# A change to a kernel

A Trainium2 kernel in raw Bass. Each change is traced through the code before it is run; then its result is given, and at the end why.

## The inputs

The reference program's inputs, by name, type and shape:

~~~text
x: float32 [16, 128, 512]
ctx_2048: float32 [16, 128, 512]
L0_xattn_Wq: float32 [512, 128]
L0_xattn_Wkv: float32 [1024, 128]
L0_xattn_Wout: float32 [128, 512]
L0_xattn_bout: float32 [128]
L0_ffn_w_gate: float32 [2048, 512]
L0_ffn_w_up: float32 [2048, 512]
L0_ffn_w_down: float32 [512, 2048]
L1_xattn_Wq: float32 [128, 128]
L1_xattn_bq: float32 [128]
L1_xattn_Wk: float32 [128, 128]
L1_xattn_bk: float32 [128]
L1_xattn_Wv: float32 [128, 128]
L1_xattn_bv: float32 [128]
L1_xattn_Wo: float32 [128, 128]
L1_xattn_bo: float32 [128]
L1_ffn_gate_weight: float32 [32, 512]
L1_ffn_gate_up_proj: float32 [32, 384, 512]
L1_ffn_down_proj: float32 [32, 512, 192]
L1_ffn_similarity: float32 [32, 32]
~~~

## The kernel

This version passes the check below. Parts that the changes do not touch are left out, as marked.

~~~python
import concourse.bass as bass
from concourse import mybir
from contextlib import ExitStack
F32 = mybir.dt.float32
F16 = mybir.dt.float16
BF16 = mybir.dt.bfloat16
U32 = mybir.dt.uint32
I32 = mybir.dt.int32
ACT = mybir.ActivationFunctionType
ALU = mybir.AluOpType
AX = mybir.AxisListType
P = 128
B, S, D = 16, 128, 512
KD = D // P
# ... lines 15 to 17 left out
FF = 2048
NC_ = FF // P
E, TOPK, SEL = 32, 8, 4
SB = 3
CAP = SB * P
# ... lines 23 to 25 left out
Q_EPS = 1e-5
MAGIC = 12582912.0
WS = 64.0
# ... lines 29 to 31 left out
        last = nc.tensor.matmul(out, a, b, start=start and n == 0, stop=stop and n == len(pairs) - 1)
    return last
def layer_norm_scales(nc, tag, stats, mv, rstd):
    with ExitStack() as ctx:
        veps = ctx.enter_context(nc.sbuf_tensor(tag + "veps", [P, B], F32))
        root = ctx.enter_context(nc.sbuf_tensor(tag + "root", [P, B], F32))
        t = ctx.enter_context(nc.sbuf_tensor(tag + "newton", [P, B], F32))
        step = ctx.enter_context(nc.semaphore(tag + "ln_step"))
        rooted = ctx.enter_context(nc.semaphore(tag + "ln_rooted"))
        block = ctx.enter_context(nc.Block())
        @block.vector
        def _(dve):
            for b in range(B):
                dve.bn_aggr(mv[:, b, :], stats[:, b, :]).then_inc(step, 1)
            dve.wait_ge(step, B)
            dve.tensor_scalar(veps[:, :], mv[:, :, 1], LN_EPS, None, ALU.add).then_inc(step, 1)
            dve.wait_ge(rooted, 1)
            dve.reciprocal(rstd[:, :], root[:, :]).then_inc(step, 1)
            dve.wait_ge(step, B + 2)
            dve.tensor_tensor(t[:, :], rstd[:, :], rstd[:, :], ALU.mult).then_inc(step, 1)
            dve.wait_ge(step, B + 3)
            dve.tensor_tensor(t[:, :], t[:, :], veps[:, :], ALU.mult).then_inc(step, 1)
            dve.wait_ge(step, B + 4)
            dve.tensor_scalar(t[:, :], t[:, :], -0.5, 1.5, ALU.mult, ALU.add).then_inc(step, 1)
            dve.wait_ge(step, B + 5)
            dve.tensor_tensor(rstd[:, :], rstd[:, :], t[:, :], ALU.mult).then_inc(step, 1)
        @block.scalar
        def _(act):
            act.wait_ge(step, B + 1)
            act.activation(root[:, :], veps[:, :], ACT.Sqrt).then_inc(rooted, 1)
def split_weights(nc, tag, items):
    with ExitStack() as ctx:
        loaded = ctx.enter_context(nc.semaphore(tag + "w_loaded"))
        scaled = ctx.enter_context(nc.semaphore(tag + "w_scaled"))
        high = ctx.enter_context(nc.semaphore(tag + "w_high"))
        block = ctx.enter_context(nc.Block())
        @block.sync
        def _(sp):
            for src, raw, _, _ in items:
                sp.dma_start(raw, src).then_inc(loaded, 16)
            sp.wait_ge(loaded, 16 * len(items))
        @block.gpsimd
        def _(pool):
            pool.wait_ge(loaded, 16 * len(items))
            for _, raw, _, _ in items:
                pool.tensor_scalar(raw, raw, WS, None, ALU.mult).then_inc(scaled, 1)
        @block.scalar
        def _(act):
            for n, (_, raw, hi, _) in enumerate(items):
                act.wait_ge(scaled, n + 1)
                act.activation(hi, raw, ACT.Copy).then_inc(high, 1)
        @block.vector
        def _(dve):
            for n, (_, raw, hi, lo) in enumerate(items):
                dve.wait_ge(high, n + 1)
                dve.tensor_tensor(lo, raw, hi, ALU.subtract)
def prepare_attention(nc, tag, items, consts, ctx_load, pool_sets, vector_sets, stats, mv, rstd, x_in=None):
    with ExitStack() as ctx:
        sem = lambda n: ctx.enter_context(nc.semaphore(tag + n))
        veps, root, t = (ctx.enter_context(nc.sbuf_tensor(tag + n, [P, B], F32)) for n in ("veps", "root", "newton"))
        loaded, const_in, scaled, high = sem("w_loaded"), sem("consts_in"), sem("w_scaled"), sem("w_high")
        step, rooted, zeroed = sem("ln_step"), sem("ln_rooted"), sem("zeroed")
        x_loaded = [sem(f"x_loaded{q}") for q in range(4)] if x_in else []
        block = ctx.enter_context(nc.Block())
        @block.sync
        def _(sp):
            for src, raw, _, _ in items:
                sp.dma_start(raw, src).then_inc(loaded, 16)
            if x_in:
                x_d, x_all = x_in
                for q in range(4):
                    sp.dma_start(x_all[:, 4 * q:4 * q + 4, :], x_d[4 * q:4 * q + 4, :, :].rearrange("b p n -> p b n")).then_inc(x_loaded[q], 16)
            ctx_load(sp)
            for q in range(len(x_loaded)):
                sp.wait_ge(x_loaded[q], 16)
            sp.wait_ge(loaded, 16 * len(items))
        @block.gpsimd
        def _(pool):
            for place, value, _ in pool_sets[:2]:
                pool.memset(place, value).then_inc(zeroed, 1)
            pool.wait_ge(loaded, 16 * len(items))
            for _, raw, _, _ in items:
                pool.tensor_scalar(raw, raw, WS, None, ALU.mult).then_inc(scaled, 1)
            for place, value, _ in pool_sets[2:]:
                pool.memset(place, value).then_inc(zeroed, 1)
        @block.scalar
        def _(act):
            for place, src in consts:
                act.dma_start(place, src).then_inc(const_in, 16)
            if x_in:
                for n, (_, raw, hi, _) in enumerate(items):
                    act.wait_ge(scaled, n + 1)
                    act.activation(hi, raw, ACT.Copy).then_inc(high, 1)
            act.wait_ge(step, (2 * B if x_in else B) + 1)
            act.activation(root[:, :], veps[:, :], ACT.Sqrt).then_inc(rooted, 1)
            if not x_in:
                for n, (_, raw, hi, _) in enumerate(items):
                    act.wait_ge(scaled, n + 1)
                    act.activation(hi, raw, ACT.Copy).then_inc(high, 1)
            act.wait_ge(const_in, 16 * len(consts))
        @block.vector
        def _(dve):
            def lows():
# ... lines 135 to 149 left out
            dve.tensor_scalar(veps[:, :], mv[:, :, 1], LN_EPS, None, ALU.add).then_inc(step, 1)
# ... lines 151 to 153 left out
            dve.reciprocal(rstd[:, :], root[:, :]).then_inc(step, 1)
            dve.wait_ge(step, first + B + 2)
            dve.tensor_tensor(t[:, :], rstd[:, :], rstd[:, :], ALU.mult).then_inc(step, 1)
# ... lines 157 to 161 left out
            dve.tensor_tensor(rstd[:, :], rstd[:, :], t[:, :], ALU.mult).then_inc(step, 1)
# ... lines 163 to 167 left out
def clear(nc, semaphores):
    with nc.Block() as block:
        @block.gpsimd
        def _(pool):
            nc.clear_and_free_semaphores(semaphores)
# ... lines 173 to 176 left out
def need(eng, sem, count):
    if not isinstance(count, int) or count > 0:
        eng.wait_ge(sem, count)
# ... lines 180 to 185 left out
def over_batches(eng, turn):
    for q in range(2):
        turn((q, q))
    with eng.Fori(1, B // 2 - 1) as it:
        for q in range(2):
# ... lines 191 to 201 stand in the diff
    TILES = 12
    FIRST = 6
# ... lines 204 to 206 left out
    with ExitStack() as ctx:
        sb = lambda n, s, t: ctx.enter_context(nc.sbuf_tensor("a0_" + n, s, t))
        sem = lambda n: semaphores.append(nc.alloc_semaphore(name="a0_" + n)) or semaphores[-1]
        ps = lambda n, s: ctx.enter_context(nc.psum_tensor("a0_" + n, s, F32))
        wq_h, wq_l = sb("wq_h", [P, H * DH0], F16), sb("wq_l", [P, H * DH0], F16)
        wkv_h, wkv_l = sb("wkv_h", [P, 2 * H * DH0], F16), sb("wkv_l", [P, 2 * H * DH0], F16)
        wo = sb("wo", [P, KD, P], F32)
# ... lines 214 to 221 stand in the diff
        ch, cl = sb("ch", [P, D], F16), sb("cl", [P, D], F16)
        negmax = sb("negmax", [P, 2, 2, KD], F32)
# ... lines 224 to 230 stand in the diff
        heads_out = sb("heads_out", [P, 2, KD, D], F32)
        sums_d = nc.dram_tensor("a0_dram_sums", (HG, D), F32, kind="Internal").ap()
        inverse_d = nc.dram_tensor("a0_dram_inverse", (HG, D), F32, kind="Internal").ap()
        ps_max, ps_st, ps_o = ps("ps_max", [P, 2, D]), ps("ps_st", [P, 2, D]), ps("ps_o", [P, 2, D])
        ps_misc, ps_tr = ps("ps_misc", [P, D]), ps("ps_tr", [P, D])
        (ctx_loaded, normed, in_high, inputs_split, projected, evac_high, lows, v_out, max_scores, maxed, tposed, maxrow, rows_in, scores, exped,
         weighted, kept, added, summed, sums_kept, sums_out, compact_in, recip, inverse_out, inverse_in, normalised, out_proj, residual) = (
# ... lines 238 to 243 stand in the diff
        prepare_attention(
# ... lines 245 to 257 stand in the diff
        def _(sp):
            def load_context(n):
                need(sp, inputs_split, n)
                sp.dma_start(ctx_in[:, :], d["ctx"][n, :, :]).then_inc(ctx_loaded, 16)
            def place_maxima(v):
                sp.wait_ge(maxrow, v + 1)
                need(sp, scores, KD * (v - ROWS + 1))
                for i in range(2):
                    at = DH0 * i
                    sp.dma_start(row[at:at + 1, v % ROWS, :], max_rows[KD * i:KD * i + KD, v % 2, :]).then_inc(rows_in, 16)
            def compact_sums(g):
                sp.wait_ge(sums_kept, g + 1)
                need(sp, compact_in, 16 * g)
                for hh in range(HG):
                    at = P // HG * hh
                    sp.dma_start(sums_d[hh:hh + 1, :], sums[at:at + 1, :]).then_inc(sums_out, 16)
# ... lines 274 to 276 left out
            def spread_inverse(g):
                sp.wait_ge(recip, g + 1)
                need(sp, inverse_in, 16 * HG * g)
                sp.dma_start(inverse_d[:, :].rearrange("h (p n) -> (h p) n", n=N16), compact[:, :]).then_inc(inverse_out, 16)
                sp.wait_ge(inverse_out, 16 * (g + 1))
# ... lines 282 to 292 stand in the diff
                    compact_sums(g)
                if s % 8 == 7 and g >= 0:
                    spread_inverse(g)
                if s % STEPS == 15 and s // STEPS + 3 < B:
                    load_context(s // STEPS + 3)
            compact_sums(GROUPS - 1)
# ... lines 299 to 304 stand in the diff
            def split_inputs(n):
                need(pool, in_high, n + 1)
                need(pool, projected, TILES * n)
                pool.tensor_tensor(xl[:, :], xn[:, :], xh[:, :], ALU.subtract)
                pool.tensor_tensor(cl[:, :], ctx_in[:, :], ch[:, :], ALU.subtract).then_inc(inputs_split, 1)
            def add_up(s):
                v, j = s // KD, s % KD
# ... lines 312 to 320 stand in the diff
                    first = total
                pool.tensor_tensor(total, first, probs[:, s % RING, :, :], ALU.add).then_inc(added, 1)
# ... lines 323 to 330 left out
            for s in range(T):
# ... lines 332 to 334 left out
                if s % STEPS == 13 and s // STEPS + 2 < B:
                    split_inputs(s // STEPS + 2)
# ... lines 337 to 339 left out
        def _(pe):
            def project(n, t, bank):
# ... lines 342 to 350 left out
                block_products(nc, bank, pairs, True, True).then_inc(projected, 1)
            def max_products(i):
                n, u, t = i // STEPS, i % STEPS // KD, i % KD
                need(pe, maxed, i)
# ... lines 355 to 361 stand in the diff
                pe.wait_ge(maxed, KD * v + KD)
                need(pe, maxrow, v)
                need(pe, sums_kept, (v - 2) // 2)
                nc.tensor.transpose(ps_tr[0:2 * KD, 0:P], negmax[:, v % 2, :, :].rearrange("p i t -> p (i t)"), ident32[:, :]).then_inc(tposed, 1)
            def score_products(s):
                n, u, j, v = s // STEPS, s % STEPS // KD, s % KD, s // KD
                need(pe, exped, s)
# ... lines 369 to 376 stand in the diff
                last.then_inc(scores, 1)
            def weigh_values(s):
                n, u, j, v = s // STEPS, s % STEPS // KD, s % KD, s // KD
# ... lines 380 to 383 left out
                for half, rows in enumerate(HALVES):
                    h = 2 * u + half
                    last = nc.tensor.matmul(ps_o[rows, v % 2, :], values[:, n % 2, j, DH0 * h:DH0 * h + DH0], probs[:, s % RING, half, :],
                                            start=j == 0, stop=j == KD - 1)
                last.then_inc(weighted, 1)
            def sum_up(g):
                pe.wait_ge(added, 6 * g + 6)
                pe.wait_ge(maxrow, min(2 * g + 4, KD * B))
# ... lines 392 to 404 stand in the diff
                project(0, t, first_bank(t))
            for i in range(KD):
# ... lines 407 to 411 left out
            for s in range(T):
                n, r = s // STEPS, s % STEPS
# ... lines 414 to 426 left out
                if r >= TILES and n > 0:
# ... lines 428 to 430 left out
                        else:
                            pe.wait_ge(residual, n - 1)
# ... lines 433 to 438 stand in the diff
            for k in range(KD):
                project_out(B - 1, k)
        @block.scalar
        def _(act):
# ... lines 443 to 450 stand in the diff
            def input_highs(n):
                need(act, normed, n + 1)
                need(act, ctx_loaded, 16 * n + 16)
                need(act, projected, TILES * n)
                act.activation(xh[:, :], xn[:, :], ACT.Copy)
                act.activation(ch[:, :], ctx_in[:, :], ACT.Copy).then_inc(in_high, 1)
            def exponential(s):
                act.wait_ge(scores, s + 1)
                if s >= RING:
                    act.wait_ge(weighted, s - RING + 1)
                    act.wait_ge(added, added_by(s - RING))
                act.activation(probs[:, s % RING, :, :], ps_st[:, :, :], ACT.Exp).then_inc(exped, 1)
            def take_out(v):
                act.wait_ge(weighted, KD * v + KD)
                need(act, out_proj, v // KD - 1)
                act.activation(heads_out[:, v // KD % 2, v % KD, :], ps_o[:, v % 2, :], ACT.Copy).then_inc(kept, 1)
            def keep_sums(g):
# ... lines 468 to 473 stand in the diff
            input_highs(1)
            for s in range(T):
                n, r = s // STEPS, s % STEPS
# ... lines 477 to 480 left out
                    take_out(s // KD - 1)
                if r < TILES and n + 1 < B:
# ... lines 483 to 488 stand in the diff
        def _(dve):
            def norm(n):
                need(dve, inputs_split, n)
# ... lines 492 to 499 stand in the diff
                if i % KD == 0:
                    need(dve, tposed, v - 1)
                dve.tensor_reduce(negmax[:, v % 2, :, i % KD], ps_max[:, :, :], AX.X, ALU.max, negate=True).then_inc(maxed, 1)
            def keep_rows(v):
                dve.wait_ge(tposed, v + 1)
                need(dve, rows_in, 32 * (v - 1))
                dve.tensor_scalar(max_rows[:, v % 2, :], ps_tr[0:2 * KD, 0:P], 1 / WS, None, ALU.mult).then_inc(maxrow, 1)
            def invert(g):
                dve.wait_ge(compact_in, 16 * (g + 1))
                dve.reciprocal(compact[:, :], compact[:, :]).then_inc(recip, 1)
            def add_residual(n):
                dve.wait_ge(out_proj, n + 1)
                xb = x_all[:, n, :]
# ... lines 513 to 518 stand in the diff
            norm(1)
            for i in range(AHEAD):
# ... lines 521 to 523 left out
            for s in range(T):
                n, r = s // STEPS, s % STEPS
# ... lines 526 to 532 left out
                    maxima(s + AHEAD)
                if s % 8 == 7 and s > 8:
# ... lines 535 to 593 stand in the diff
    AHEAD = 24
    HG = 4
    MR = 96
    M = 2 * DH1
# ... lines 598 to 602 left out
    with ExitStack() as ctx:
        sb = lambda n, s, t: ctx.enter_context(nc.sbuf_tensor("a1_" + n, s, t))
        sem = lambda n: semaphores.append(nc.alloc_semaphore(name="a1_" + n)) or semaphores[-1]
        ps = lambda n, s: ctx.enter_context(nc.psum_tensor("a1_" + n, s, F32))
        w_h, w_l = sb("w_h", [P, 5, P], F16), sb("w_l", [P, 5, P], F16)
        w_raw = sb("w_raw", [P, 5, P], F32)
# ... lines 609 to 614 left out
        qk_h, qk_l = sb("qk_h", [P, 2, D], F16), sb("qk_l", [P, 2, D], F16)
# ... lines 616 to 630 left out
        ps_max, ps_st, ps_o = ps("ps_max", [P, 2, D]), ps("ps_st", [P, 2, D]), ps("ps_o", [P, 2, D])
        ps_misc, ps_tr = ps("ps_misc", [P, D]), ps("ps_tr", [P, D])
        (ctx_loaded, bias_set, normed, in_high, inputs_split, projected, rot_step, rotated, evac_high, lows, ring_set, ones_set,
         max_scores, maxed, tposed, maxrow, rows_in, scores, exped, v_sum, weighted, kept, sums_out, compact_in, recip, inverse_out, inverse_in,
         normalised, out_proj, residual) = (sem(n) for n in (
# ... lines 636 to 650 left out
        block = ctx.enter_context(nc.Block())
# ... lines 652 to 654 left out
        def _(sp):
# ... lines 656 to 672 left out
            def store_sums(g):
                sp.wait_ge(kept, g + 1)
                need(sp, compact_in, 16 * (g - 1))
                for hh in range(HG):
                    at = M * hh + DH1
# ... lines 678 to 767 left out
        def _(pe):
# ... lines 769 to 779 left out
            def max_product(i):
                n, g, t, hh = i // STEPS, i // 16, i % 16 // HG, i % HG
# ... lines 782 to 796 left out
            def score_product(s):
                n, g, j, hh = s // STEPS, s // 16, s % 16 // HG, s % HG
# ... lines 799 to 901 left out
        def _(dve):
# ... lines 903 to 916 left out
            def maxima(i):
# ... lines 918 to 921 left out
                at = KD * (i % HG) + i % 16 // HG
# ... lines 923 to 931 left out
            def invert(g):
                dve.wait_ge(compact_in, 16 * (g + 1))
                dve.reciprocal(compact[:, g % 2, :], compact[:, g % 2, :]).then_inc(recip, 1)
# ... lines 935 to 941 left out
            dve.tensor_scalar(vecs[:, 0:4], vecs[:, 0:4], WS, None, ALU.mult).then_inc(bias_set, 1)
            dve.tensor_scalar(bv[:, :], bv[:, :], WS, None, ALU.mult).then_inc(bias_set, 1)
# ... lines 944 to 954 left out
            for s in range(STEPS * B):
                n, r = s // STEPS, s % STEPS
                if s + AHEAD < STEPS * B:
                    max_step(s + AHEAD)
                elif s + AHEAD == STEPS * B + 2:
# ... lines 960 to 968 left out
                if r == AT_OUT + 1 and n > 0:
                    add_residual(n - 1)
# ... lines 971 to 977 stand in the diff
    LAG = 19
    PREPARED_AT = (2, 6, 10, 14)
    HALF = FF // 2
    VECTOR_BLOCKS = (0, 2, 3)
# ... lines 982 to 990 stand in the diff
        had = sb("had", [P, NA, NA * P], F16)
        ones = sb("ones", [P, P], F32)
# ... lines 993 to 996 left out
        shift = sb("shift", [P, B], F32)
# ... lines 998 to 1002 left out
        hh, hl = sb("hh", [P, 2, NC_, G * P], F16), sb("hl", [P, 2, NC_, G * P], F16)
# ... lines 1004 to 1006 left out
        magic = sb("magic", [P, 2], F32)
        q = sb("q", [P, FF], BF16)
        qT = sb("qT", [P, NC_, P], BF16)
        nothing = sb("nothing", [P, P], F32)
        ps_f = ctx.enter_context(nc.psum_tensor("f_f", [P, NB, NA * P], F32))
        ps_gu = ctx.enter_context(nc.psum_tensor("f_gu", [P, 2, G * P], F32))
        ps_qT = ctx.enter_context(nc.psum_tensor("f_ps_qT", [P, NC_ // 2, P], BF16))
        ps_misc = ctx.enter_context(nc.psum_tensor("f_misc", [P, D], F32))
        (const_in, const_set, had_set, shifted, normed, amax_step, amax_ready, x_rounded, xq_ready, diag_ready, x_tposed, xT_kept, spread, gs_ready,
         g_done, u_done, gate_scaled, silued, h_ready, paired, butterflied, high_done, low_done, f_done, peaked, peak_step, scale_ready, rounded,
         q_ready, q_tposed, qT_kept, y_done, y_added, nothing_set, lower_cleared) = (sem(n) for n in (
# ... lines 1018 to 1020 left out
        block = ctx.enter_context(nc.Block())
# ... lines 1022 to 1030 left out
        def next_tile(n):
            g, at = n // NC_ + 1, n % NC_
# ... lines 1033 to 1043 left out
        SLOTS = range(LAG + 4 * B)
        HIGH_AT = {NB * A + (6 if A in VECTOR_BLOCKS else 7 if A == 1 else 5): A for A in range(CH // NB)}
        @block.sync
        def _(sp):
            sp.dma_start(hb[:, :, :].rearrange("p a n -> p (a n)"), d["had"]).then_inc(const_in, 16)
            sp.dma_start(ident32[:, :], d["ident"]).then_inc(const_in, 16)
            sp.wait_ge(nothing_set, 1)
            for n in range(B):
                lower = y_tok[SEL * P * (B + n):SEL * P * (B + n + 1), :]
                sp.dma_start(lower.rearrange("(p k) (c n) -> p (k c) n", k=SEL, n=P), nothing[:, :].unsqueeze(1).to_broadcast([P, SEL * KD, P])).then_inc(lower_cleared, 16)
            sp.wait_ge(const_in, 32)
            sp.wait_ge(lower_cleared, 16 * B)
# ... lines 1056 to 1071 left out
        def _(pool):
            pool.memset(magic[:, 0:1], MAGIC).then_inc(const_set, 1)
            pool.memset(magic[:, 1:2], -MAGIC).then_inc(const_set, 1)
            pool.memset(ones[:, :], 1.0).then_inc(const_set, 1)
            pool.memset(nothing[:, :], 0.0).then_inc(nothing_set, 1)
            pool.wait_ge(const_in, 32)
            pool.tensor_copy(had[:, :, :].rearrange("p a n -> p (a n)"), hb[:, :, :].rearrange("p a n -> p (a n)")).then_inc(had_set, 1)
            for A in range(CH // NB):
                if A not in VECTOR_BLOCKS:
                    for step in range(4):
                        butterflies(pool, A, step)
                g, blk = A // NA, slice(NB * (A % NA), NB * (A % NA) + NB)
                pool.wait_ge(high_done, A + 1)
                pool.tensor_tensor(hl[:, g % 2, blk, :], hb[:, :, :], hh[:, g % 2, blk, :], ALU.subtract).then_inc(low_done, 1)
        @block.tensor
        def _(pe):
# ... lines 1088 to 1103 left out
            def gate_product(n):
                g, cols = n // NC_, slice(P * (n % NC_), P * (n % NC_) + P)
# ... lines 1106 to 1109 left out
            def up_product(n):
                g, cols = n // NC_, slice(P * (n % NC_), P * (n % NC_) + P)
# ... lines 1112 to 1123 left out
            def transpose_quantised(i, half):
                pe.wait_ge(q_ready, 2 * i + half + 1)
                need(pe, qT_kept, 2 * i + half)
                for c in range(NC_ // 2):
                    at = HALF * half + P * c
# ... lines 1129 to 1335 left out
def mixture_of_experts(nc, x_all, mv, rstd, ident, d, y_tok, out):
    T = B
    with ExitStack() as ctx:
        sb = lambda n, s, t: ctx.enter_context(nc.sbuf_tensor("m_" + n, s, t))
# ... lines 1340 to 1344 left out
        rows = nc.dram_tensor("m_rows", (T * P, 2 * D), F16, kind="Internal").ap()
        table = nc.dram_tensor("m_table", (E * CAP, 2), U32, kind="Internal").ap()
# ... lines 1347 to 1355 left out
    n, q, half = e
# ... lines 1357 to 1366 left out
        n, q, half = tile
        need(pool, scattered[q], 16 * SEL * half)
        pool.sem_inc(held, 1)
        at = TOPK * n + first
        pool.tensor_copy(idx_now[:, q, :], slot[:, at:at + SEL] if isinstance(n, int) else slot[:, bass.ds(at, SEL)]).then_inc(set_, 1)
        at = 2 * TOPK * n + 2 * first
# ... lines 1373 to 1381 left out
def route(nc, xT, comb, w8, slot, flags, rows, table, x_all, mv, rstd, ident, d):
    T, K = B, TOPK
    with ExitStack() as ctx:
        sb = lambda n, s, t: ctx.enter_context(nc.sbuf_tensor("r_" + n, s, t))
        sem = lambda n: ctx.enter_context(nc.semaphore("r_" + n))
# ... lines 1387 to 1392 left out
        before = sb("before", [P, P], F32)
# ... lines 1394 to 1405 left out
        with nc.sbuf_tensor("r_xn", [P, 2, D], F32) as xn, nc.sbuf_tensor("r_xs", [P, 2, 2 * D], F16) as xs, \
                nc.psum_tensor("r_t", [P, 2, 2 * KD, P], F16) as ps_t, nc.psum_tensor("r_l", [P, 2, D], F32) as ps_l, nc.Block() as block:
# ... lines 1408 to 1429 left out
            def _(pool):
                pool.memset(simb[:, :, :], 0.0).then_inc(sim_zero, 1)
                pool.memset(empty[:, :], int(NO_SLOT)).then_inc(pool_set, 1)
                place = places[:, :].rearrange("p (t h k c) -> p t h k c", h=2, k=SEL, c=2)
                for h in range(2):
                    pool.iota(place[:, :, h, :, 0], [[P, T], [0, SEL]], base=0, channel_multiplier=1)
                    pool.iota(place[:, :, h, :, 1], [[SEL * P, T], [1, SEL]], base=SEL * B * P * h, channel_multiplier=SEL)
                def turn(tile):
                    n, q, _ = tile
                    need(pool, high, n + 1)
                    pool.tensor_tensor(xs[:, q, D:2 * D], xn[:, q, :], xs[:, q, 0:D], ALU.subtract).then_inc(split, 1)
                over_tiles(pool, turn)
# ... lines 1442 to 1526 left out
        step, exp_in, exp_done, oh_ready, oht, oht_kept, sim_done, sims_kept = (sem(n) for n in (
            "step", "exp_in", "exp_done", "oh_ready", "oht", "oht_kept", "sim_done", "sims_kept"))
# ... lines 1529 to 1533 left out
            def _(act):
                act.wait_ge(exp_in, 1)
                act.activation(expd[:, :, :], probs[:, :, :], ACT.Exp).then_inc(exp_done, 1)
            @block.gpsimd
            def _(pool):
                pool.wait_ge(slots_made, 1)
                scatter_tokens(pool, slot, places, table, idx_now, tok_now, set_upper, scattered_upper, held, 0)
                pool.wait_ge(slots_made, 2)
                pool.wait_ge(flagged, 1)
                with pool.If(lower_kept(pool, flags) > 0):
                    scatter_tokens(pool, slot, places, table, idx_now, tok_now, set_lower, scattered_lower, held, SEL)
# ... lines 1545 to 1572 left out
                def link(ins):
                    at[0] += 1
                    ins.then_inc(step, 1)
                    dve.wait_ge(step, at[0])
# ... lines 1577 to 1660 left out
def experts_on_slots(nc, flags, rows, table, y_tok, d):
    DB = DFF - P
    LO = slice(P - DB, P)
    GU = KD * 2 * DFF
    WD = 2 * D
    with ExitStack() as ctx:
        sb = lambda n, s, t: ctx.enter_context(nc.sbuf_tensor("s_" + n, s, t))
        sem = lambda n: ctx.enter_context(nc.semaphore("s_" + n))
        raw = sb("raw", [P, 2, GU + WD], F32)
# ... lines 1670 to 1681 left out
        ps_t = ctx.enter_context(nc.psum_tensor("s_t", [P, 2, 2 * KD, P], F16))
# ... lines 1683 to 1689 left out
        idx_in, dest_in, loaded, gathered, y_sent = ([sem(f"{n}{q}") for q in range(2)] for n in ("idx_in", "dest_in", "loaded", "gathered", "y_sent"))
        rows_clear = sem("rows_clear")
        block = ctx.enter_context(nc.Block())
# ... lines 1693 to 1912 left out
def combine_tokens(nc, flags, w8, y_tok, x_all, out):
    BUFS = 4
    with ExitStack() as ctx:
        sb = lambda n, s, t: ctx.enter_context(nc.sbuf_tensor("c_" + n, s, t))
        sem = lambda n: ctx.enter_context(nc.semaphore("c_" + n))
        yg = sb("yg", [P, BUFS, SEL, D], F32)
        loaded_lower, loaded = ([sem(f"{n}{q}") for q in range(BUFS)] for n in ("loaded_lower", "loaded"))
        added_lower, added, partial_lower, partial, stored = (sem(n) for n in ("added_lower", "added", "partial_lower", "partial", "stored"))
        block = ctx.enter_context(nc.Block())
        @block.sync
        def _(sp):
            with sp.If(slots_suffice(sp, flags) > 0):
                def load(n, part, loaded_, added_):
                    need(sp, added_, n - BUFS + 1)
                    at = SEL * P * (B * part + n)
                    sp.dma_start(yg[:, n % BUFS, :, :].rearrange("p k n -> p (k n)"),
                                 y_tok[at:at + SEL * P, :].rearrange("(p k) n -> p (k n)", k=SEL)).then_inc(loaded_[n % BUFS], 16)
                with sp.If(lower_kept(sp, flags) > 0):
                    for n in range(B):
                        load(n, 1, loaded_lower, added_lower)
                    sp.wait_ge(added_lower, B)
                for n in range(B):
                    load(n, 0, loaded, added)
                for q in range(BUFS):
                    sp.wait_ge(loaded[q], 16 * (B // BUFS))
        @block.vector
        def _(dve):
            with dve.If(slots_suffice(dve, flags) > 0):
                def add(n, first, loaded_, partial_, added_):
                    dve.wait_ge(loaded_[n % BUFS], 16 * (n // BUFS) + 16)
                    for k in range(SEL):
                        at = TOPK * n + first + k
                        if k > 0:
                            dve.wait_ge(partial_, (SEL - 1) * n + k)
                        dve.scalar_tensor_tensor(x_all[:, n, :], yg[:, n % BUFS, k, :], w8[:, at:at + 1], x_all[:, n, :], ALU.mult, ALU.add).then_inc(
                            added_ if k == SEL - 1 else partial_, 1)
                with dve.If(lower_kept(dve, flags) > 0):
                    for n in range(B):
                        add(n, SEL, loaded_lower, partial_lower, added_lower)
                    dve.wait_ge(added_lower, B)
                for n in range(B):
                    add(n, 0, loaded, partial, added)
        @block.scalar
        def _(act):
            with act.If(slots_suffice(act, flags) > 0):
                for n in range(B):
                    act.wait_ge(added, n + 1)
                    act.dma_start(out[n, :, :], x_all[:, n, :]).then_inc(stored, 16)
                act.wait_ge(stored, 16 * B)
def experts_on_all(nc, flags, xT, comb, x_all, d, out):
# ... lines 1963 to 1967 left out
    GU = KD * 2 * DFF
    with ExitStack() as ctx:
        sb = lambda n, s, t: ctx.enter_context(nc.sbuf_tensor("e_" + n, s, t))
        sem = lambda n: ctx.enter_context(nc.semaphore("e_" + n))
        waits_held = sem("waits_held")
        raw = sb("raw", [P, GU + 2 * D], F32)
# ... lines 1974 to 1979 left out
        raw_zero, loaded, highed, w_split = sem("raw_zero"), sem("loaded"), sem("highed"), sem("w_split")
# ... lines 1981 to 1983 left out
        block = ctx.enter_context(nc.Block())
# ... lines 1985 to 2004 left out
        def _(pool):
            with pool.If(slots_suffice(pool, flags) < 1):
                pool.memset(h[:, :, 1, :], 0.0).then_inc(raw_zero, 1)
                pool.memset(raw[:, GU + D:GU + 2 * D], 0.0).then_inc(raw_zero, 1)
                pool.sem_inc(h_split, C2)
                with pool.Fori(0, E // U) as it:
                    for s in range(NS):
                        n = NS * it + s
                        pool.wait_ge(h_made, n + 1 + C2)
                        pool.wait_ge(y_done, 4 * n - 4 + C_Y)
                        p = s % 2
                        pool.sem_inc(waits_held, 1)
                        pool.tensor_copy(h_h[:, p, :, :], h[:, p, :, :]).then_inc(h_high, 1)
                        pool.wait_ge(h_high, n + 1)
                        pool.tensor_tensor(h_l[:, p, :, :], h[:, p, :, :], h_h[:, p, :, :], ALU.subtract).then_inc(h_split, 1)
# ... lines 2020 to 2077 left out
        def _(dve):
            with dve.If(slots_suffice(dve, flags) < 1):
                dve.sem_inc(h_made, C2)
                dve.sem_inc(y_added, C2)
                dve.wait_ge(raw_zero, 1)
                def weight_lows(e, u):
                    dve.wait_ge(highed, e + 1)
                    dve.scalar_tensor_tensor(w_l[:, u, :], raw[:, :], WS, w_h[:, u, :], ALU.mult, ALU.subtract).then_inc(w_split, 1)
                def add(n, s):
                    for t in range(4):
# ... lines 2088 to 2091 left out
                        dve.scalar_tensor_tensor(x_all[:, tile, :], ps_y[:, t % 2, :], w, x_all[:, tile, :], ALU.mult, ALU.add).then_inc(y_added, 1)
                expert = [0]
                def turn(it, last):
                    expert[0] = U * it
                    for s in range(NS):
# ... lines 2097 to 2100 left out
                        dve.scalar_tensor_tensor(h[:, p, 0, :], ps_gu[:, 3 * p + 2, :], 1 / WS, sg[:, p, 0, :], ALU.mult, ALU.mult)
                        dve.scalar_tensor_tensor(h[LO, p, 1, :], ps_gu[LO, 3 * p + 1, :], 1 / WS, sg[LO, p, 1, :], ALU.mult, ALU.mult).then_inc(h_made, 1)
# ... lines 2103 to 2112 left out
def build(nc, d, out):
    with ExitStack() as ctx:
        sb = lambda n, s, t: ctx.enter_context(nc.sbuf_tensor(n, s, t))
        x_all = sb("x_all", [P, B, D], F32)
        stats = sb("stats", [P, B, 6], F32)
        mv = sb("mv", [P, B, 2], F32)
        rstd = sb("rstd", [P, B], F32)
# ... lines 2120 to 2128 stand in the diff
def host_layout(np, inp):
    a = {k: np.asarray(v) for k, v in inp.items()}
    col = lambda v: v.reshape(-1, 1)
    half = DH1 // 2
    swap = np.arange(P).reshape(H, 2, half)[:, ::-1, :].reshape(-1)
    arr = {
        "x": a["x"], "ctx": a["ctx_2048"],
        "wq0T": a["L0_xattn_Wq"].T, "wkv0T": a["L0_xattn_Wkv"].T, "wout0T": a["L0_xattn_Wout"].T, "bout0": col(a["L0_xattn_bout"]),
        "wgT": a["L0_ffn_w_gate"].T, "wuT": a["L0_ffn_w_up"].T, "wdT": a["L0_ffn_w_down"].T,
# ... lines 2138 to 2177 left out
~~~

## The check

Each version is built for the chip and then run in the instruction-level simulator with its race detector on. The run must end, and the outputs must be finite and agree with the reference within bounds. A version can fail by a data race, a semaphore race, a deadlock, NaN or inf, wrong values, a read of memory that it has not written, or a refusal by the build. The simulator fills memory that was never written with NaN and refuses most reads of bytes that still belong to an earlier tile.

## Change 1, to the kernel above

~~~diff
--- before.py
+++ after.py
@@ -191,11 +191,18 @@
             turn((2 * it + q, q))
     for q in range(2):
         turn((B - 2 + q, q))
-def first_attention(nc, x_all, stats, mv, rstd, d):
+def first_attention(nc, x_all, stats, mv, rstd, wq, means, d):
     STEPS = 16
     T = STEPS * B
     AHEAD = 8
-    RING = 6
+    RING = 5
+    CHUNKS = 3 * KD * FF // D
+    PER = CHUNKS // 3
+    SLOTS = 3
+    UPS = 3
+    QK = 7
+    SUMMED_FROM, ROUNDED_FROM = STEPS, 8 * STEPS
+    MEANS_AT = 7 * STEPS + 2
     ROWS = 3
     HG = 4
     GROUPS = 2 * B
@@ -214,8 +221,13 @@
         bout = sb("bout", [P, 1], F32)
         ident32 = sb("ident32", [P, P], F32)
         shift = sb("shift", [P, P], F16)
-        ones = sb("ones", [P, P // HG], F32)
-        qk_h, qk_l = sb("qk_h", [P, 2, 2 * KD, D], F16), sb("qk_l", [P, 2, 2 * KD, D], F16)
+        ones = sb("ones", [P, P], F32)
+        magic = sb("magic", [P, 2], F32)
+        w_raw = sb("w_raw", [P, SLOTS, D], F32)
+        w_part = sb("w_part", [P, CHUNKS], F32)
+        w_sums = sb("w_sums", [P, 3], F32)
+        w_inv = sb("w_inv", [P, 3], F32)
+        qk_h, qk_l = sb("qk_h", [P, QK, 2, D], F16), sb("qk_l", [P, QK, 2, D], F16)
         values = sb("values", [P, 2, KD, H * DH0], F32)
         ctx_in, xn = sb("ctx_in", [P, D], F32), sb("xn", [P, D], F32)
         xh, xl = sb("xh", [P, D], F16), sb("xl", [P, D], F16)
@@ -224,7 +236,7 @@
         max_rows = sb("max_rows", [2 * KD, 2, P], F16)
         row = sb("row", [P, ROWS, D], F16)
         probs = sb("probs", [P, RING, 2, D], F32)
-        added_up = sb("added_up", [P, 2, HG, D], F32)
+        added_up = sb("added_up", [P, UPS, 2, D], F32)
         sums = sb("sums", [P, D], F32)
         compact = sb("compact", [P, N16], F32)
         inverse = sb("inverse", [P, 2, D], F32)
@@ -238,6 +250,8 @@
              sem(n) for n in (
                  "ctx_loaded normed in_high inputs_split projected evac_high lows v_out max_scores maxed tposed maxrow rows_in scores exped "
                  "weighted kept added summed sums_kept sums_out compact_in recip inverse_out inverse_in normalised out_proj residual").split())
+        w_in = [sem(f"w_in{q}") for q in range(SLOTS)]
+        w_used, w_rounded, w_step, w_total = (sem(n) for n in ("w_used", "w_rounded", "w_step", "w_total"))
         def first_context(sp):
             sp.dma_start(ctx_in[:, :], d["ctx"][0, :, :]).then_inc(ctx_loaded, 16)
         raw = heads_out[:, 0, :, :].rearrange("p k n -> p (k n)")
@@ -245,13 +259,21 @@
             nc, "a0_", [(d["wq0T"], raw[:, 0:D], wq_h[:, :], wq_l[:, :]), (d["wkv0T"], raw[:, D:3 * D], wkv_h[:, :], wkv_l[:, :])],
             [(ident32[:, :], d["ident"]), (wo[:, :, :], d["wout0T"].rearrange("(k p) n -> p k n", p=P)), (bout[:, :], d["bout0"])],
             first_context,
-            [(row[:, :, :].bitcast(U32), 0, 0), (shift[:, :], WS, 0)], [(ones[:, :], 1.0, 0)], stats, mv, rstd[:, :, 0], (d["x"], x_all))
+            [(row[:, :, :].bitcast(U32), 0, 0), (shift[:, :], WS, 0)], [(ones[:, :], 1.0, 0), (magic[:, 0:1], MAGIC, 0), (magic[:, 1:2], -MAGIC, 0)], stats, mv, rstd[:, :, 0], (d["x"], x_all))
         block = ctx.enter_context(nc.Block())
         def first_bank(t):
             return (ps_misc[:, :], ps_tr[:, :], ps_st[:, 0, :], ps_st[:, 1, :], ps_o[:, 0, :], ps_o[:, 1, :])[t % FIRST]
         def tile_left(eng, n, t):
             need(eng, lows, 8 * n + min(t + 1, 8))
             need(eng, v_out, KD * n + max(t - 7, 0))
+        def chunk_used_at(m):
+            return SUMMED_FROM + 2 * m if m < CHUNKS else ROUNDED_FROM + 2 * (m - CHUNKS)
+        def chunk_at(s):
+            if SUMMED_FROM <= s < SUMMED_FROM + 2 * CHUNKS and s % 2 == 0:
+                return (s - SUMMED_FROM) // 2
+            if ROUNDED_FROM <= s < ROUNDED_FROM + 2 * CHUNKS and s % 2 == 0:
+                return CHUNKS + (s - ROUNDED_FROM) // 2
+            return None
         def added_by(s):
             return 3 * (s // KD) + max(1, s % KD)
         @block.sync
@@ -282,11 +304,19 @@
                 need(sp, normalised, 2 * g)
                 for hh in range(HG):
                     sp.dma_start(inverse[HALVES[hh % 2], hh // 2, :], inverse_d[hh:hh + 1, :].to_broadcast([DH0, D])).then_inc(inverse_in, 16)
+            def load_chunk(m):
+                need(sp, w_used, m - SLOTS + 1)
+                w, c = m % CHUNKS // PER, m % PER
+                src = d[("wgT", "wuT", "wdT")[w]]
+                cols = src.shape[1] // D
+                sp.dma_start(w_raw[:, m % SLOTS, :], src[P * (c // cols):P * (c // cols) + P, D * (c % cols):D * (c % cols) + D]).then_inc(w_in[m % SLOTS], 16)
             load_context(1)
             place_maxima(0)
             load_context(2)
             for s in range(T):
                 g = s // 8 - 1
+                if chunk_at(s + 6) is not None:
+                    load_chunk(chunk_at(s + 6))
                 if s % KD == 2 and s // KD + 1 < KD * B:
                     place_maxima(s // KD + 1)
                 if s % 8 == 4 and g >= 0:
@@ -299,6 +329,8 @@
             spread_inverse(GROUPS - 1)
             sp.wait_ge(ctx_loaded, 16 * B)
             sp.wait_ge(rows_in, 32 * KD * B)
+            for q in range(SLOTS):
+                sp.wait_ge(w_in[q], 16 * 2 * CHUNKS // SLOTS)
             sp.wait_ge(inverse_in, 16 * HG * GROUPS)
         @block.gpsimd
         def _(pool):
@@ -312,9 +344,9 @@
                 if j == 0:
                     return
                 pool.wait_ge(exped, s + 1)
-                total = added_up[:, v // 2 % 2, 2 * (v % 2):2 * (v % 2) + 2, :]
+                total = added_up[:, v % UPS, :, :]
                 if j == 1:
-                    need(pool, summed, v // 2 - 1)
+                    need(pool, summed, (v - UPS) // 2 + 1)
                     first = probs[:, (s - 1) % RING, :, :]
                 else:
                     pool.wait_ge(added, added_by(s - 1))
@@ -355,7 +387,7 @@
                 if t == 0:
                     pe.wait_ge(evac_high, 8 * n + 2 * u + 2)
                 for half, rows in enumerate(HALVES):
-                    last = nc.tensor.matmul(ps_max[:, half, :], qk_h[rows, n % 2, 2 * u, P * t:P * t + P], qk_h[rows, n % 2, 2 * u + 1, :],
+                    last = nc.tensor.matmul(ps_max[:, half, :], qk_h[rows, i // KD % QK, 0, P * t:P * t + P], qk_h[rows, i // KD % QK, 1, :],
                                             start=True, stop=True)
                 last.then_inc(max_scores, 1)
             def transpose_maxima(v):
@@ -369,8 +401,8 @@
                 if j == 0:
                     pe.wait_ge(rows_in, 32 * (v + 1))
                     pe.wait_ge(lows, 8 * n + 2 * u + 2)
-                q_h, q_l = qk_h[:, n % 2, 2 * u, :], qk_l[:, n % 2, 2 * u, :]
-                k_h, k_l = (a[:, n % 2, 2 * u + 1, P * j:P * j + P] for a in (qk_h, qk_l))
+                q_h, q_l = qk_h[:, v % QK, 0, :], qk_l[:, v % QK, 0, :]
+                k_h, k_l = (a[:, v % QK, 1, P * j:P * j + P] for a in (qk_h, qk_l))
                 for m, (a, b) in enumerate(((k_h, q_h), (k_l, q_h), (k_h, q_l), (shift[:, :], row[:, v % ROWS, :]))):
                     for half, rows in enumerate(HALVES):
                         last = nc.tensor.matmul(ps_st[:, half, :], a[rows, :], b[rows, :], start=m == 0, stop=m == 3)
@@ -392,13 +424,18 @@
                 need(pe, sums_kept, g)
                 for hh in range(HG):
                     at = P // HG * hh
-                    last = nc.tensor.matmul(ps_tr[at:at + P // HG, :], ones[:, :], added_up[:, g % 2, hh, :], start=True, stop=True)
+                    last = nc.tensor.matmul(ps_tr[at:at + P // HG, :], ones[:, 0:P // HG], added_up[:, (2 * g + hh // 2) % UPS, hh % 2, :], start=True, stop=True)
                 last.then_inc(summed, 1)
             def project_out(n, k):
                 pe.wait_ge(normalised, KD * n + k + 1)
                 last = nc.tensor.matmul(ps_misc[:, :], wo[:, k, :], heads_out[:, n % 2, k, :], start=k == 0, stop=k == KD - 1)
                 if k == KD - 1:
                     last.then_inc(out_proj, 1)
+            def total_weights():
+                pe.wait_ge(w_step, 1)
+                pe.wait_ge(maxrow, MEANS_AT // KD + 2)
+                need(pe, sums_kept, MEANS_AT // 8)
+                nc.tensor.matmul(ps_tr[:, 0:3], ones[:, :], w_sums[:, :], start=True, stop=True).then_inc(w_total, 1)
             for t in range(TILES):
                 if t >= FIRST:
                     tile_left(pe, 0, t - FIRST)
@@ -433,6 +470,10 @@
                     project_out(n - 1, r - TILES)
                 if s % 8 == 3 and s > 8:
                     sum_up(s // 8 - 1)
+                if s == MEANS_AT + 4:
+                    total_weights()
+                if s == MEANS_AT + 5:
+                    pe.wait_ge(w_step, 3)
             weigh_values(T - 1)
             sum_up(GROUPS - 1)
             pe.wait_ge(residual, B - 1)
@@ -443,8 +484,9 @@
             def evacuate(n, t, bank):
                 act.wait_ge(projected, TILES * n + t + 1)
                 if t < 8:
-                    need(act, scores, STEPS * (n - 1))
-                    act.activation(qk_h[:, n % 2, t, :], bank, ACT.Copy, scale=1 / WS).then_inc(evac_high, 1)
+                    v = KD * n + t // 2
+                    need(act, scores, KD * (v - QK + 1))
+                    act.activation(qk_h[:, v % QK, t % 2, :], bank, ACT.Copy, scale=1 / WS).then_inc(evac_high, 1)
                 else:
                     need(act, weighted, STEPS * (n - 1))
                     act.activation(values[:, n % 2, t - 8, :], bank, ACT.Copy, scale=1 / WS).then_inc(v_out, 1)
@@ -468,6 +510,19 @@
                 act.wait_ge(summed, g + 1)
                 need(act, sums_out, 16 * HG * g)
                 act.activation(sums[:, :], ps_tr[:, :], ACT.Copy).then_inc(sums_kept, 1)
+            def chunk(m):
+                w, c = m % CHUNKS // PER, m % PER
+                raw_w, out_w = w_raw[:, m % SLOTS, :], wq[:, w, D * c:D * c + D]
+                act.wait_ge(w_in[m % SLOTS], 16 * (m // SLOTS + 1))
+                if m < CHUNKS:
+                    act.activation(out_w, raw_w, ACT.Abs, accum_out=w_part[:, m:m + 1]).then_inc(w_used, 1)
+                else:
+                    act.wait_ge(w_step, 3)
+                    act.activation(raw_w, raw_w, ACT.Identity, bias=magic[:, 0:1], scale=w_inv[:, w:w + 1]).then_inc(w_rounded, 1)
+            def chunk_sign(m):
+                w, c = m % CHUNKS // PER, m % PER
+                act.wait_ge(w_rounded, m - CHUNKS + 1)
+                act.activation(wq[:, w, D * c:D * c + D], w_raw[:, m % SLOTS, :], ACT.Sign, bias=magic[:, 1:2], scale=1.0).then_inc(w_used, 1)
             input_highs(0)
             for t in range(TILES):
                 evacuate(0, t, first_bank(t))
@@ -483,6 +538,10 @@
                     evacuate(n + 1, r, ps_misc[:, :])
                 if r == 13 and n + 2 < B:
                     input_highs(n + 2)
+                if chunk_at(s) is not None:
+                    chunk(chunk_at(s))
+                if s > ROUNDED_FROM and chunk_at(s - 1) is not None:
+                    chunk_sign(chunk_at(s - 1))
             take_out(KD * B - 1)
             keep_sums(GROUPS - 1)
         @block.vector
@@ -492,8 +551,9 @@
                 dve.tensor_scalar(xn[:, :], x_all[:, n, :], mv[:, n, 0:1], rstd[:, n, :], ALU.subtract, ALU.mult).then_inc(normed, 1)
             def low(n, t, bank):
                 dve.wait_ge(evac_high, 8 * n + t + 1)
-                need(dve, scores, STEPS * (n - 1))
-                dve.scalar_tensor_tensor(qk_l[:, n % 2, t, :], bank, 1 / WS, qk_h[:, n % 2, t, :], ALU.mult, ALU.subtract).then_inc(lows, 1)
+                v = KD * n + t // 2
+                need(dve, scores, KD * (v - QK + 1))
+                dve.scalar_tensor_tensor(qk_l[:, v % QK, t % 2, :], bank, 1 / WS, qk_h[:, v % QK, t % 2, :], ALU.mult, ALU.subtract).then_inc(lows, 1)
             def maxima(i):
                 v = i // KD
                 dve.wait_ge(max_scores, i + 1)
@@ -513,6 +573,14 @@
                 dve.scalar_tensor_tensor(xb, ps_misc[:, :], bout[:, :], xb, ALU.add, ALU.add).then_inc(residual, 1)
                 dve.wait_ge(residual, n + 1)
                 dve.bn_stats(stats[:, n, :], xb)
+            def weight_sums():
+                dve.wait_ge(w_used, CHUNKS)
+                dve.tensor_reduce(w_sums[:, :], w_part[:, :].rearrange("p (w c) -> p w c", w=3), AX.X, ALU.add).then_inc(w_step, 1)
+            def weight_means():
+                dve.wait_ge(w_total, 1)
+                dve.tensor_scalar(means[:, :], ps_tr[:, 0:3], 1.0 / (D * FF), Q_EPS, ALU.mult, ALU.max).then_inc(w_step, 1)
+                dve.wait_ge(w_step, 2)
+                dve.reciprocal(w_inv[:, :], means[:, :]).then_inc(w_step, 1)
             norm(0)
             for t in range(8):
                 low(0, t, first_bank(t))
@@ -535,59 +603,14 @@
                     invert(s // 8 - 1)
                 if r == 12 and n + 2 < B:
                     norm(n + 2)
+                if s == MEANS_AT:
+                    weight_sums()
+                if s == MEANS_AT + 5:
+                    weight_means()
             add_residual(B - 2)
             invert(GROUPS - 1)
             add_residual(B - 1)
     clear(nc, semaphores)
-def quantise_weights(nc, wq, means, d):
-    N = KD * FF
-    with ExitStack() as ctx:
-        sb = lambda n, s, t: ctx.enter_context(nc.sbuf_tensor("qw_" + n, s, t))
-        sem = lambda n: ctx.enter_context(nc.semaphore("qw_" + n))
-        raw = sb("raw", [P, 3, N], F32)
-        part = sb("part", [P, 3, P], F32)
-        psum_in = sb("psum_in", [P, 3], F32)
-        inv = sb("inv", [P, 3], F32)
-        ones = sb("ones", [P, P], F32)
-        total = ctx.enter_context(nc.psum_tensor("qw_total", [P, 4], F32))
-        loaded, step, one_set, summed = [sem(f"loaded{n}") for n in range(3)], sem("step"), sem("one_set"), sem("summed")
-        block = ctx.enter_context(nc.Block())
-        @block.sync
-        def _(sp):
-            for n, name in enumerate(("wgT", "wuT", "wdT")):
-                sp.dma_start(raw[:, n, :].rearrange("p (k n) -> p k n", k=N // d[name].shape[1]),
-                             d[name].rearrange("(k p) n -> p k n", p=P)).then_inc(loaded[n], 16)
-            for n in range(3):
-                sp.wait_ge(loaded[n], 16)
-        @block.gpsimd
-        def _(pool):
-            pool.memset(ones[:, :], 1.0).then_inc(one_set, 1)
-        @block.tensor
-        def _(pe):
-            pe.wait_ge(one_set, 1)
-            for n in range(3):
-                pe.wait_ge(step, 9 * n + 2)
-                nc.tensor.matmul(total[:, n:n + 1], ones[:, :], psum_in[:, n:n + 1], start=True, stop=True).then_inc(summed, 1)
-        @block.vector
-        def _(dve):
-            for n in range(3):
-                at = [9 * n]
-                def link(ins):
-                    at[0] += 1
-                    ins.then_inc(step, 1)
-                    dve.wait_ge(step, at[0])
-                dve.wait_ge(loaded[n], 16)
-                w = raw[:, n, :]
-                link(dve.tensor_reduce(part[:, n, :], w.rearrange("p (a b) -> p a b", a=P), AX.X, ALU.add, apply_absolute_value=True))
-                link(dve.tensor_reduce(psum_in[:, n:n + 1], part[:, n, :], AX.X, ALU.add))
-                dve.wait_ge(summed, n + 1)
-                link(dve.tensor_scalar(means[:, n:n + 1], total[:, n:n + 1], 1.0 / (D * FF), Q_EPS, ALU.mult, ALU.max))
-                link(dve.reciprocal(inv[:, n:n + 1], means[:, n:n + 1]))
-                link(dve.tensor_scalar(w, w, inv[:, n:n + 1], 1.0, ALU.mult, ALU.min))
-                link(dve.tensor_scalar(w, w, -1.0, MAGIC, ALU.max, ALU.add))
-                link(dve.tensor_scalar(wq[:, n, :], w, -MAGIC, None, ALU.add))
-                at[0] += 2
-                dve.sem_inc(step, 2)
 def rotary_attention(nc, x_all, stats, mv, rstd, d):
     STEPS = 32
     RING = 3
@@ -971,7 +994,7 @@
             invert(GROUPS - 1)
             add_residual(B - 1)
     clear(nc, semaphores)
-def ternary_ffn(nc, x_all, stats, mv, rstd, ident, d, y_tok):
+def ternary_ffn(nc, x_all, stats, mv, rstd, wq, means, ident, d, y_tok):
     G = 4
     NA, NB = 4, 4
     CH = (B // G) * NC_
@@ -982,9 +1005,6 @@
     with ExitStack() as ctx:
         sb = lambda n, s, t: ctx.enter_context(nc.sbuf_tensor("f_" + n, s, t))
         sem = lambda n: ctx.enter_context(nc.semaphore("f_" + n))
-        wq = sb("wq", [P, 3, KD * FF], BF16)
-        means = sb("means", [P, 3], F32)
-        quantise_weights(nc, wq, means, d)
         wg = wq[:, 0, :].rearrange("p (k n) -> p k n", k=KD)
         wu = wq[:, 1, :].rearrange("p (k n) -> p k n", k=KD)
         wd = wq[:, 2, :].rearrange("p (k n) -> p k n", k=NC_)
@@ -2120,9 +2140,10 @@
         ident = sb("ident", [P, P], BF16)
         y_tok = nc.dram_tensor("m_y_tok", (2 * SEL * B * P, D), F32, kind="Internal").ap()
         rstd3 = rstd[:, :].unsqueeze(2)
-        first_attention(nc, x_all, stats, mv, rstd3, d)
-        layer_norm_scales(nc, "ln1_", stats, mv, rstd)
-        ternary_ffn(nc, x_all, stats, mv, rstd3, ident, d, y_tok)
+        with nc.sbuf_tensor("wq", [P, 3, KD * FF], BF16) as wq, nc.sbuf_tensor("means", [P, 3], F32) as means:
+            first_attention(nc, x_all, stats, mv, rstd3, wq, means, d)
+            layer_norm_scales(nc, "ln1_", stats, mv, rstd)
+            ternary_ffn(nc, x_all, stats, mv, rstd3, wq, means, ident, d, y_tok)
         rotary_attention(nc, x_all, stats, mv, rstd3, d)
         layer_norm_scales(nc, "ln3_", stats, mv, rstd)
         mixture_of_experts(nc, x_all, mv, rstd3, ident, d, y_tok, out)
~~~

### Trace

1. Hunks in order.
 - Constants: `RING` 6→5, `CHUNKS`=3·4·2048/512=48, `PER`=16, `SLOTS`=3, `UPS`=3, `QK`=7, `MEANS_AT`=114.
 - SBUF: `ones` widens; `magic`, `w_raw`, `w_part`, `w_sums`, `w_inv` are new; `qk_h`/`qk_l` become 7-slot rings; `added_up` has 3 slots.
 - Semaphores: `w_in[3]`, `w_used`, `w_rounded`, `w_step`, `w_total`.
 - Memsets of `magic`; helper `chunk_at`; SP `load_chunk`; Pool `add_up` slots and wait.
 - PE: operand indices, and `total_weights` into `ps_tr`.
 - ACT: `evacuate`, `chunk`, `chunk_sign`. DVE: `low`, `weight_sums`, `weight_means`.
 - `quantise_weights` goes; `wq` and `means` move to `build`.

2. Space, per partition in bytes. Outer: 32768+384+128+64+256 = 33600, plus `wq` 49152 and `means` 12 = 82764. Attention: weights in F16 6144, `wo` 2048, `bout` 4, `ident32` 512, `shift` 256, `ones` 512, `magic` 8, `w_raw` 6144, `w_part` 192, `w_sums`+`w_inv` 24, so 15844. Then qk 28672, `values` 16384, inputs 8192, `negmax` 64, `max_rows` 512, `row` 3072, `probs` 20480, `added_up` 12288, `sums` 2048, `compact` 64, `inverse` 4096, `heads_out` 16384: 128100. With 192 for the Newton tensors the total is 211056. The Trainium skill's SBUF page gives about 208 KiB usable, 212992. It fits by about 1,800 bytes, and rounding a few tiny tensors up costs about 100. PSUM stays at 2+2+2+1+1 = 8 banks.

3. `RING`=5. `exponential(s)` waits `weighted` s-4 and `added_by(s - 5)`. For s=5 this is weighted 1 and added 1; the add at j=1 reads slots 0 and 1, so slot 0 is free. For s=255, s-5=250 gives 3·62+2=188, exactly the add at j=2 of v=62. Closed.

4. `added_up` ring. Wait `(v - UPS) // 2 + 1`: v=2 gives 0, v=3 gives 1 (slot 0 held v=0, group 0), v=5 gives 2 (slot 2 held v=2, group 1), v=63 gives 31 (v=60, group 30). `sum_up(30)` stands at PE s=251 and the add at s=253, so it can be met. `sum_up` reads `(2 * g + hh // 2) % UPS, hh % 2`, the pair Pool wrote.

5. qk ring. `evacuate` waits `KD * (v - QK + 1)` scores: v=7 waits 4, which is every score of v=0. The maximum products of v=0 precede those scores on PE. Does the wait stall the look-ahead? At n+1, r=7 it asks for 16n+4 scores while ACT is at 16n+7. It is met by earlier PE work. `low` carries the same wait. The indices `i // KD % QK`, `v % QK` and `v = KD * n + t // 2` name the same slot.

6. Loads. `load_chunk(m)` stands at SP s=10+2m and waits `w_used` m-2. m=0 waits for nothing; m=3 waits 1 (slot 0); m=48 waits 46, the use of chunk 45 in slot 0; m=95 waits 93, chunk 92 in slot 2. The reader waits `16 * (m // SLOTS + 1)`; chunk m+3 is issued only after chunk m was used, so each `w_in` has one load in flight. The final wait is 1536//3=512 = 32 loads of 16. No mixed count.

7. Can SP be held in a cycle? In the first pass, SP at s=16 waits for chunk 0 at ACT s=16. In the second, load 51 at SP s=128 needs `chunk_sign(48)` at ACT s=129. ACT 129 needs scores of v=32, whose rows SP placed at s=126, and chunk 48, loaded at SP s=122. For s=8g+12 the sums for the group are compacted after the load, but ACT s+1 needs only the previous group's `sums_out`, at SP 8g+4. Closed on the printed waits.

8. Layout. For `wgT`, cols=4: chunk c reads rows P·(c//4), columns D·(c%4), and lands at D·c = 2048·(c//4)+512·(c%4). For `wdT`, cols=1: rows P·c land at 512·c. Both match `wg` and `wd` as the FFN views them. `w_part` column m=16w+c matches the `(w c)` reduction.

9. Arithmetic. The old path clamps, adds MAGIC and subtracts it. The new one stores fma(w, inv, MAGIC) in F32, then takes `ACT.Sign` with bias -MAGIC. The stored value is MAGIC plus an integer, so the sign equals the clamped round. The ScalarE page of the Trainium skill gives scale and bias as immediates or per-partition operands before the function. `chunk_sign` waits `w_rounded` m-47 for the in-place write. Abs overwrites all of `wq` first, and Sign rewrites it later on the same engine. The `accum_out` destination is F32. `magic` is set in the preparing block; the loop over `vector_sets` is left out.

10. Means chain. DVE s=114 waits `w_used` 48, met by ACT s=110. PE s=118 waits `w_step` 1. DVE s=119 waits `w_total`; PE waits `w_step` 3 at the end of 119. ACT chunk 48 at s=128 waits 3. DVE 119 needs `max_scores` 128 and tile 6 of projection; the new PE wait is last in the printed body, so the cycle closes open. `invert(13)` needs SP s=116, where no chunk load stands.

11. `ps_tr` bank. `total_weights` waits `maxrow` 114//4+2=30 and `sums_kept` 14. `sum_up(13)` at s=115 is the last sum, so 14 is right. Is 30 enough? Maximum products of v=30 end at PE s=115. `sum_up(13)`, waiting only 30 at s=115, implies transpose 30 comes later, at 116 or after. If it comes by 118, its reader `keep_rows(30)` needs `maxrow` 31, and 30 does not cover it.

12. Another edge may cover it: `max_products(126)` waits `maxed` 126, so DVE `maxima(125)` of its s=117 is complete. After `maxima` in the DVE body the printed lines hold only `invert`, `norm`, the new calls; hence `keep_rows` stands before `maxima`. If it stands at s=116 or 117, it is finished before the total is written. If at 118, or if the transpose is at 119, the bank races. The deciding lines (PE 414-426, DVE 526-532) are left out. `place_maxima` at s%4==2 and scores at s%4==0 favour an early transpose and copy. After the total, the `w_step` 3 wait guards transpose 31 and `sum_up(14)` at 123.

13. Removed block: its semaphores and waits go together. `means` and `wq` are written before the first attention block ends and read in the FFN. `clear` receives the new semaphores, since `sem` appends them.

14. Forecast: the rings, counts, layout and space close. The riskiest access is the write of `ps_tr[:, 0:3]`, against the row copy of v=30; `need(pe, maxed, i)` at i=126 most likely orders it, with the copy's exact place unseen. A bank race is the main alternative. A pass is more likely.

Verdict before the run: it passes the check (chance of passing: 69 in 100).

### Result

The version failed with a data race.

~~~text
PsumBankConflict: PSUM bank conflict (core 0): PE WRITE(a0_ps_tr) and the earlier DVE READ(a0_ps_tr) both use PSUM bank 7, partitions 0-31, and nothing orders them: the earlier instruction is DVE instruction #305 and engine PE is only synchronized with DVE instructions through #304.
Prior Instruction I-10680 : DVE TensorScalarPtr wait:S[a0_rows_in]>=928 out=[dt.float16@a0_max_rows_set:[[256, 8], [1, 128]]] in=[dt.float32@a0_ps_tr_set:[[512, 8], [1, 128]], 0.015625] op0=AluOpType.mult reverse0=False op1=AluOpType.bypass reverse1=False apply_transpose=False is_tensor_scalar_addr=False is_scalar_tensor_tensor=False is_tensor_tensor_scan=False negate_second_output=False  update:S[a0_maxrow]++1
Current Instruction I-4772 :  PE Matmult wait:S[a0_sums_kept]>=14 out=[dt.float32@a0_ps_tr_set:[[512, 128], [1, 3]]] in=[dt.float32@a0_w_sums_set:[[3, 128], [1, 3]], dt.float32@a0_ones_set:[[128, 128], [1, 128]]] start_tensor_calc=True stop_tensor_calc=True tile_size=(128, 128) tile_position=(0, 0)  update:S[a0_w_total]++1
~~~

## Trying a fix

Step 11 found it: the prior TensorScalarPtr, waiting `rows_in` 928 = 32·(30-1), is `keep_rows(30)`, which raises `maxrow` to 31, while the current Matmult in `total_weights` follows only 30. Its wait must ask 31; the printed `sum_up` wait needs no change.

~~~diff
--- before.py
+++ after.py
@@ -434,5 +434,5 @@
             def total_weights():
                 pe.wait_ge(w_step, 1)
-                pe.wait_ge(maxrow, MEANS_AT // KD + 2)
+                pe.wait_ge(maxrow, MEANS_AT // KD + 3)
                 need(pe, sums_kept, MEANS_AT // 8)
                 nc.tensor.matmul(ps_tr[:, 0:3], ones[:, :], w_sums[:, :], start=True, stop=True).then_inc(w_total, 1)
~~~

The wait becomes 28+3=31 and orders the row copy before the total. No cycle arises: the copy already ran before this matmult, so transpose 30 stands earlier on PE, and DVE needs `w_total` only in `weight_means`. Transpose 31 likely stays behind the `w_step` 3 wait. Space is unchanged. The remaining risk is a hidden fault in the second pass over the weights, in `chunk_sign` or in rounding at ties, none of which this run reached. Chance of passing: 86 in 100.

The patched version passed the check.

The run confirms that waiting for the last reader's own increment cures the bank conflict, and that the second pass over the weights meets the check; the patched version was not run on a chip. Writing the count as `(MEANS_AT + 4) // KD + 2` is the same number taken from the call's step. The lines that place transpose 31 are left out; the passing run reported no race between it and the read of the totals in `weight_means`.

## Why change 1 failed

The Trainium skill's PSUM page decides: a TensorE write and a VectorE read on one bank and quadrant at once raise `PSUM_COLLISION` and spoil the read. A chip is exposed to that, and to columns 0 to 2 being replaced before they are copied; how often is not run. Before the change the totals had a PSUM tensor of their own, `qw_total`, in a separate block.

The trace in hindsight. Step 12 went wrong. Step 11 had already found that "30 does not cover it". Step 12 then leaned on `max_products(126)` waiting `maxed` 126, and held it likely that the copy stands at s = 116 or 117, since the phases "favour an early transpose and copy". That was a guess about position.

The printed code gives no reason for it. `maxima(124)` waits only `tposed` 30, that is transposes 0 to 29, so the copy of v = 30 may follow `maxima(124)` and `maxima(125)`. A `maxed` count covers the copy only if the copy comes before the counted `maxima` on the DVE queue. The run shows that it did not.

Comparing the argument with the call site would have raised the doubt again: `MEANS_AT // KD + 2` is evaluated at 114 while the call is at 118, against `2 * g + 4` for a call at 115. Step 14 named the right access and the right rival outcome, then weighed them the wrong way.

Step 6 places every `load_chunk(m)` at SP s = 10 + 2m, which holds only for the first 48 loads. From m = 48 the place is 26 + 2m, so load 48 stands at 122, as step 7 uses. The verdict did not turn on it.

To carry over. To carry over: when a new PE write borrows a PSUM bank that DVE empties, compute the semaphore count for the step where the call stands, and require an order after the last reader, such as a wait on the increment of the last reader itself, or on one of a compute instruction shown to stand after that reader on the same engine's queue.
